# A change to a kernel

A Trainium2 kernel in Tile for eight cores. Each change is traced through the code before it is run; then its result is given, and at the end why.

## The inputs

From the reference program:

~~~python
kernel_name = 'mk_seq_postln_d1_jaxref_r8_0e9e3f'
~~~

The reference program's inputs, by name, type and shape, before any split over the cores:

~~~text
L0_attn_x: bfloat16 [4, 1024, 256]
L0_attn_Wq: bfloat16 [256, 2048]
L0_attn_Wk: bfloat16 [256, 512]
L0_attn_Wv: bfloat16 [256, 512]
L0_attn_Wo: bfloat16 [2048, 256]
L0_ffn_gate_w: bfloat16 [8, 256]
L0_ffn_w_up: bfloat16 [704, 256]
L0_ffn_w_gate: bfloat16 [704, 256]
L0_ffn_w_down: bfloat16 [256, 704]
L0_ffn_up_A: bfloat16 [8, 16, 256]
L0_ffn_up_B: bfloat16 [8, 704, 16]
L0_ffn_gate_A: bfloat16 [8, 16, 256]
L0_ffn_gate_B: bfloat16 [8, 704, 16]
L0_ffn_down_A: bfloat16 [8, 16, 704]
L0_ffn_down_B: bfloat16 [8, 256, 16]
~~~

## The kernel

This version passes the check below.

~~~python
from contextlib import ExitStack
import ml_dtypes
import numpy as np
import concourse.bass as bass
import concourse.tile as tile
from concourse import mybir
BF = mybir.dt.bfloat16
F32 = mybir.dt.float32
U32 = mybir.dt.uint32
H16 = mybir.dt.float16
ACT = mybir.ActivationFunctionType
ALU = mybir.AluOpType
AX = mybir.AxisListType
EN = mybir.EngineType
SCALE = 1.0 / float(np.sqrt(128.0))
NEG = -1e30
EPS = 1e-5
def input_shard_spec():
    return {"L0_attn_x": (("core_a", "core_b"), None, None)}
def _masks():
    r = np.arange(128)[:, None] % 64
    j = np.arange(64)[None, :]
    cur = np.where(j <= r, 0.0, NEG)
    prev = np.where(j > r, 0.0, NEG)
    none = np.full((128, 64), NEG)
    even = np.concatenate([cur, prev], 1)
    odd = np.concatenate([prev, cur], 1)
    first = np.concatenate([cur, none], 1)
    norm = np.concatenate([even, even, odd, odd], 1)
    firsts = np.concatenate([np.concatenate([first, first, odd, odd], 1), norm], 0)
    return norm.astype(ml_dtypes.bfloat16), firsts.astype(ml_dtypes.bfloat16)
def kernel(tc, ins, outs):
    nc = tc.nc
    x = ins["L0_attn_x"][0]
    Wq, Wk, Wv, Wo = (ins["L0_attn_" + n] for n in ("Wq", "Wk", "Wv", "Wo"))
    g = lambda n: ins["L0_ffn_" + n]
    out = outs[0][:, :, :].flatten_outer_dims()
    pid = nc.partition_id()
    par = pid % 2
    norm, firsts = _masks()
    c_mask = nc.inline_tensor(norm, name="c_mask")
    c_first = nc.inline_tensor(firsts, name="c_first")
    c_ident = nc.inline_tensor(np.eye(128).astype(ml_dtypes.bfloat16), name="c_ident")
    c_ident2 = nc.inline_tensor(np.tile(np.eye(64), (2, 2)).astype(ml_dtypes.bfloat16), name="c_ident2")
    c_identh = nc.inline_tensor(np.eye(128).astype(np.float16), name="c_identh")
    c_identf = nc.inline_tensor(np.eye(128).astype(np.float32), name="c_identf")
    c_iota = nc.inline_tensor(np.tile((np.arange(128) // 16)[None, :], (128, 1)).astype(np.float16), name="c_iota")
    osel = np.zeros((8, 2, 8), np.float32)
    for p in range(8):
        osel[p, :, p ^ 1] = 1.0
    c_osel = nc.inline_tensor(osel.reshape(16, 8), name="c_osel")
    groups = [list(range(8))]
    with ExitStack() as es:
        P1 = es.enter_context(tc.tile_pool(name="p1", bufs=1))
        W = es.enter_context(tc.tile_pool(name="work", bufs=2))
        W3 = es.enter_context(tc.tile_pool(name="work3", bufs=3))
        PB = es.enter_context(tc.tile_pool(name="psb", bufs=2, space=bass.MemoryType.PSUM))
        PS = es.enter_context(tc.tile_pool(name="pss", bufs=4, space=bass.MemoryType.PSUM))
        def big():
            return PB.tile([128, 1024], F32, name="big", tag="big")
        def small(dt=F32):
            return PS.tile([128, 512 if dt == F32 else 1024], dt, name="small" + str(dt)[-4:], tag="small")
        es.enter_context(tc.manual_schedule(engines={EN.PE, EN.Activation, EN.DVE, EN.Pool}))
        xs = P1.tile([128, 5, 256], BF, name="xs")
        ident = P1.tile([128, 128], BF, name="ident")
        ident2 = P1.tile([128, 128], BF, name="ident2")
        wk = P1.tile([128, 2, 512], BF, name="wk")
        wq = P1.tile([128, 2, 2048], BF, name="wq")
        wv = P1.tile([128, 2, 512], BF, name="wv")
        maskf = P1.tile([128, 512], BF, name="maskf")
        mask = P1.tile([128, 512], BF, name="mask")
        identh = P1.tile([128, 128], H16, name="identh")
        warm = P1.tile([128, 512], BF, name="warm")
        nc.vector.memset(warm[:], 0.0)
        tiny = P1.tile([128, 1], F32, name="tiny")
        nc.vector.memset(tiny[:], 0.0)
        Wr = lambda w: w.rearrange("(c p) n -> p c n", p=128)
        nc.sync.dma_start(out=xs[:, 0, :], in_=x[384:512, :])
        nc.scalar.dma_start(out=ident[:], in_=c_ident[:, :])
        nc.sync.dma_start(out=xs[:, 1:5, :], in_=x[bass.ds(par * 512, 512), :].rearrange("(t p) d -> p t d", p=128))
        nc.scalar.dma_start(out=wk[:], in_=Wr(Wk[:, :]))
        nc.scalar.dma_start(out=wq[:, :, 0:512], in_=Wr(Wq[:, 0:512]))
        nc.scalar.activation(out=tiny[:], in_=tiny[:], func=ACT.Exp)
        nc.sync.dma_start(out=maskf[:], in_=c_first[bass.ds(par * 128, 128), :])
        nc.sync.dma_start(out=ident2[:], in_=c_ident2[:, :])
        nc.sync.dma_start(out=wq[:, :, 512:1024], in_=Wr(Wq[:, 512:1024]))
        nc.sync.dma_start(out=wv[:], in_=Wr(Wv[:, :]))
        nc.sync.dma_start(out=mask[:], in_=c_mask[:, :])
        nc.sync.dma_start(out=wq[:, :, 1024:1536], in_=Wr(Wq[:, 1024:1536]))
        nc.sync.dma_start(out=identh[:], in_=c_identh[:, :])
        nc.sync.dma_start(out=wq[:, :, 1536:2048], in_=Wr(Wq[:, 1536:2048]))
        ubs = P1.tile([64, 8, 11, 16], BF, name="ubs")
        gbs = P1.tile([64, 8, 11, 16], BF, name="gbs")
        for t, n in ((ubs, "up_B"), (gbs, "gate_B")):
            nc.sync.dma_start(out=t[:].rearrange("p e l r -> p e (l r)"),
                              in_=g(n).rearrange("e (p l) r -> p e (l r)", l=11))
        dbs = P1.tile([64, 8, 4, 16], BF, name="dbs")
        nc.sync.dma_start(out=dbs[:].rearrange("p e l r -> p e (l r)"),
                          in_=g("down_B").rearrange("e (p l) r -> p e (l r)", l=4))
        wo = P1.tile([128, 16, 256], BF, name="wo")
        nc.sync.dma_start(out=wo[:], in_=Wo[:, :].rearrange("(h p) n -> p h n", p=128))
        gws = P1.tile([8, 256], BF, name="gws")
        nc.sync.dma_start(out=gws[:], in_=g("gate_w")[:, :])
        wds = P1.tile([128, 3, 64], BF, name="wds")
        nc.sync.dma_start(out=wds[:, 0:2, :], in_=g("w_down")[:, 640:704].rearrange("(c p) h -> p c h", p=128))
        nc.sync.dma_start(out=wds[:, 2, :], in_=g("down_A").rearrange("e r h -> (e r) h")[:, 640:704])
        identf = P1.tile([128, 128], F32, name="identf")
        nc.sync.dma_start(out=identf[:], in_=c_identf[:, :])
        iota = P1.tile([128, 128], H16, name="iota")
        nc.sync.dma_start(out=iota[:], in_=c_iota[:, :])
        oselt = P1.tile([2, 8], F32, name="oselt")
        nc.sync.dma_start(out=oselt[:], in_=c_osel[bass.ds(pid * 2, 2), :])
        mhalf = P1.tile([128, 4], F32, name="mhalf")
        nc.gpsimd.memset(mhalf[:], -0.5)
        eb9 = P1.tile([2, 1], F32, name="eb9")
        nc.gpsimd.memset(eb9[:], float(np.e))
        def evac(e, o, i):
            if e == "a":
                nc.scalar.copy(out=o, in_=i)
            else:
                nc.vector.tensor_copy(out=o, in_=i)
        mm = nc.tensor.matmul
        wps = big()
        for _ in range(8):
            mm(wps[:, 0:512], warm[:, 0:128], warm[:], start=True, stop=True, skip_group_check=True)
        xT = P1.tile([128, 2, 640], BF, name="xT")
        for c in range(2):
            ps = small(BF)
            for t in range(5):
                nc.tensor.transpose(ps[:, t * 128:(t + 1) * 128], xs[:, t, c * 128:(c + 1) * 128], ident[:])
            evac("av"[c], xT[:, c, :], ps[:, 0:640])
        kT = P1.tile([128, 4, 832], H16, name="kT")
        vA = P1.tile([128, 4, 512], H16, name="vA")
        vB = P1.tile([128, 4, 512], H16, name="vB")
        qT = P1.tile([128, 4, 8, 4, 64], H16, name="qT")
        def kproj(h):
            def f(e):
                ps = small()
                for c in range(2):
                    mm(ps[:], wk[:, c, h * 128:(h + 1) * 128], xT[:, c, 128:640], start=c == 0, stop=c == 1)
                pv = ps[:].rearrange("p (m a j) -> p m a j", m=4, a=2)
                evac("a", kT[:, h, 0:256].rearrange("p (m j) -> p m j", m=4), pv[:, :, 0, :])
                evac("v", kT[:, h, 320:576].rearrange("p (m j) -> p m j", m=4), pv[:, :, 1, :])
            return f
        def khalo(e):
            ps = small()
            for h in range(4):
                for c in range(2):
                    mm(ps[:, h * 64:(h + 1) * 64], wk[:, c, h * 128:(h + 1) * 128], xT[:, c, 64:128],
                       start=c == 0, stop=c == 1)
            evac(e, kT[:, :, 256:320], ps[:, 0:256].rearrange("p (h j) -> p h j", h=4))
        def kpair(h, n):
            if n % 2 == 0:
                o, st = (n // 2) * 64, 256
            else:
                o, st = ((n - 1) // 2) * 64, 320
            return kT[:, h, o:o + 2 * st].rearrange("p (a b) -> p a b", a=2)[:, :, 0:64]
        def vproj(m):
            def f(e):
                ps = small()
                for c in range(2):
                    mm(ps[:], xT[:, c, (m + 1) * 128:(m + 2) * 128], wv[:, c, :], start=c == 0, stop=c == 1)
                if m >= 0:
                    evac(e, vA[:, m, :], ps[:])
                    nc.gpsimd.tensor_copy(out=vB[0:64, m, :], in_=vA[0:64, m, :])
                    if m < 3:
                        nc.gpsimd.tensor_copy(out=vB[64:128, m + 1, :], in_=vA[64:128, m, :])
                else:
                    evac(e, vB[64:128, 0, :], ps[64:128, :])
            return f
        def qproj(h, r):
            def f(e):
                hq = h * 4 + r
                ps = small()
                for c in range(2):
                    mm(ps[:], wq[:, c, hq * 128:(hq + 1) * 128], xT[:, c, 128:640], start=c == 0, stop=c == 1)
                o, i = qT[:, h, :, r, :], ps[:].rearrange("p (n j) -> p n j", n=8)
                if e == "a":
                    nc.scalar.mul(out=o, in_=i, mul=SCALE)
                else:
                    nc.vector.tensor_scalar(out=o, in0=i, scalar1=SCALE, scalar2=None, op0=ALU.mult)
            return f
        wuT = P1.tile([128, 2, 704], BF, name="wuT")
        wgT = P1.tile([128, 2, 704], BF, name="wgT")
        wdT = P1.tile([128, 6, 256], BF, name="wdT")
        daT = P1.tile([128, 6, 128], BF, name="daT")
        ubT = P1.tile([128, 704], BF, name="ubT")
        gbT = P1.tile([128, 704], BF, name="gbT")
        dbT = P1.tile([128, 256], BF, name="dbT")
        aaT = P1.tile([128, 2, 2, 128], BF, name="aaT")
        gwT = P1.tile([128, 2, 8], BF, name="gwT")
        nc.sync.dma_start_transpose(out=wuT[:], in_=g("w_up")[:, :])
        nc.sync.dma_start_transpose(out=wgT[:], in_=g("w_gate")[:, :])
        for i, n in enumerate(("up_A", "gate_A")):
            nc.sync.dma_start_transpose(out=aaT[:, i, :, :], in_=g(n).rearrange("e r h -> (e r) h"))
        nc.sync.dma_start_transpose(out=wdT[:, 0:5, :], in_=g("w_down")[:, 0:640])
        nc.sync.dma_start_transpose(out=daT[:, 0:5, :], in_=g("down_A").rearrange("e r h -> (e r) h")[:, 0:640])
        def prep_d(e):
            ps = small(BF)
            for o in (0, 64):
                for c in range(3):
                    nc.tensor.transpose(ps[o:o + 64, c * 128:(c + 1) * 128], wds[:, c, :], ident[:])
            evac(e, wdT[:, 5, :], ps[:, 0:256])
            evac(e, daT[:, 5, :], ps[:, 256:384])
        srs = {}
        def prep_b0(s, d, L):
            sr = P1.tile([64, L, 8, 16], BF, name="sr" + d.name)
            nc.gpsimd.tensor_copy(out=sr[:].rearrange("p l e r -> p e l r"), in_=s[:])
            srs[d.name] = sr
        def prep_b(d, L):
            def f(e):
                sr = srs[d.name]
                ps = small(BF)
                for l in range(L):
                    nc.tensor.transpose(ps[:, l * 64:(l + 1) * 64], sr[:, l, :, :].rearrange("p e r -> p (e r)"), ident[0:64, 0:64])
                evac(e, d[:].rearrange("p (q l) -> p q l", l=L), ps[:, 0:L * 64].rearrange("p (l q) -> p q l", l=L))
            return f
        def prep_g(e):
            ps = small(BF)
            for c in range(2):
                nc.tensor.transpose(ps[:, c * 8:(c + 1) * 8], gws[:, c * 128:(c + 1) * 128], ident[0:8, 0:8])
            evac(e, gwT[:], ps[:, 0:16].rearrange("p (c e) -> p c e", c=2))
        aT = P1.tile([128, 16, 512], H16, name="aT")
        units = [(hf, h) for hf in range(2) for h in range(4)]
        St, Nm, Ex, Sm, Pn_, PT_, O_ = ({} for _ in range(7))
        def att_s(u):
            hf, h = units[u]
            S = St[u] = big()
            for b in range(2):
                mk = maskf if (hf == 0 and b == 0) else mask
                hb = slice(b * 64, (b + 1) * 64)
                mm(S[:, b * 512:(b + 1) * 512], ident2[hb, :], mk[hb, :], start=True, stop=True, skip_group_check=True)
            for t in range(8):
                n, rp = hf * 4 + t // 2, t % 2
                mm(S[:, t * 128:(t + 1) * 128].rearrange("p (a b) -> p a b", a=2),
                   qT[:, h, n, rp * 2:rp * 2 + 2, :].rearrange("p a b -> p (a b)"),
                   kpair(h, n), start=False, stop=True, skip_group_check=True)
        def att_r(u):
            nm = Nm[u] = W3.tile([128, 8], F32, name="nm")
            nc.vector.tensor_reduce(out=nm[:], in_=St[u][:].rearrange("p (t k) -> p t k", t=8), axis=AX.X, op=ALU.max, negate=True)
        def att_x(u, a, b):
            if a == 0:
                Ex[u] = W3.tile([128, 8, 128], H16, name="Pt")
                Sm[u] = W3.tile([128, 8], F32, name="sm")
            for t in range(a, b):
                nc.scalar.activation(out=Ex[u][:, t, :], in_=St[u][:, t * 128:(t + 1) * 128], func=ACT.Exp,
                                     bias=Nm[u][:, t:t + 1], scale=1.0, accum_out=Sm[u][:, t:t + 1])
        def att_n(u, split=8):
            rc = W3.tile([128, 8], F32, name="rc")
            Pn = Pn_[u] = W3.tile([128, 8, 128], H16, name="Pn")
            nc.vector.reciprocal(out=rc[:], in_=Sm[u][:])
            for eng, ts in ((nc.gpsimd, slice(8 - split, 8)), (nc.vector, slice(0, 8 - split))):
                w = ts.stop - ts.start
                if w:
                    eng.tensor_tensor(out=Pn[:, ts, :], in0=Ex[u][:, ts, :],
                                      in1=rc[:, ts].unsqueeze(2).to_broadcast([128, w, 128]), op=ALU.mult)
        def att_t(u):
            pp = PT_[u] = small(H16)
            for t in range(8):
                nc.tensor.transpose(pp[:, t * 128:(t + 1) * 128], Pn_[u][:, t, :], identh[:])
        def att_e(u):
            pp = PT_[u]
            PT = PT_[u] = W3.tile([128, 4, 256], H16, name="PT")
            nc.vector.tensor_copy(out=PT[:].rearrange("p a b -> p (a b)"), in_=pp[:])
        def att_v(u):
            hf, h = units[u]
            O_[u] = [small() for _ in range(2)]
            for b in range(2):
                for i in range(2):
                    n = hf * 4 + b * 2 + i
                    v = vA[:, (n - 1) // 2, :] if n % 2 else vB[:, n // 2, :]
                    mm(O_[u][b][:, i * 256:(i + 1) * 256], v[:, h * 128:(h + 1) * 128], PT_[u][:, b * 2 + i, :], start=True, stop=True)
        def att_g(u, es_="av"):
            hf, h = units[u]
            for b in range(2):
                n0 = hf * 4 + b * 2
                evac(es_[b], aT[:, h * 4:(h + 1) * 4, n0 * 64:(n0 + 2) * 64].rearrange("p r (n j) -> p n r j", n=2),
                     O_[u][b][:].rearrange("p (n r j) -> p n r j", n=2, r=4))
        yh = P1.tile([128, 4, 256], H16, name="yh")
        yT = P1.tile([128, 2, 512], H16, name="yT")
        mT = P1.tile([128, 2, 512], H16, name="mT")
        md = P1.tile([128, 512], H16, name="md")
        m8 = P1.tile([128, 4, 8], F32, name="m8")
        lmx = P1.tile([2, 2], F32, name="lmx")
        both = P1.tile([2, 2, 2], F32, name="both")
        ones2 = P1.tile([2, 128], F32, name="ones2")
        nc.vector.memset(ones2[:], 1.0)
        ones1 = P1.tile([128, 1], F32, name="ones1")
        nc.vector.memset(ones1[:], 1.0)
        eb8 = P1.tile([128, 8], F32, name="eb8")
        nc.gpsimd.memset(eb8[:], float(np.e))
        eP = P1.tile([128, 4, 2], F32, name="eP")
        z = P1.tile([128, 2, 2, 512], BF, name="z")
        st = {}
        def ln_s(tag, r):
            n = r.shape[1]
            bs = W.tile([128, n, 6], F32, name="bs" + tag)
            for t in range(n):
                nc.vector.bn_stats(out=bs[:, t, :], in_=r[:, t, :])
            return bs
        def ln_t(tag, bs):
            n = bs.shape[1]
            ag = W.tile([128, n, 2], F32, name="ag" + tag)
            for t in range(n):
                nc.vector.bn_aggr(out=ag[:, t, :], in_=bs[:, t, :])
            ve = W.tile([128, n], F32, name="ve" + tag)
            nc.vector.tensor_scalar(out=ve[:], in0=ag[:, :, 1], scalar1=EPS, scalar2=None, op0=ALU.add)
            rs = W.tile([128, n], F32, name="rs" + tag)
            nc.gpsimd.tensor_tensor(out=rs[:], in0=ve[:], in1=mhalf[:, 0:n], op=ALU.pow)
            return ag, rs
        def ln_b(r, ag, rs, o, t):
            nc.vector.tensor_scalar(out=o, in0=r[:, t, :], scalar1=ag[:, t, 0:1], scalar2=rs[:, t:t + 1],
                                    op0=ALU.subtract, op1=ALU.mult)
        def wo_p(p, a, b):
            if a == 0:
                st["wo", p] = small()
            ps = st["wo", p]
            for hq in range(a, b):
                for t in range(2):
                    ts = slice((p * 2 + t) * 128, (p * 2 + t + 1) * 128)
                    mm(ps[:, t * 256:(t + 1) * 256], aT[:, hq, ts], wo[:, hq, :], start=hq == 0 and t == 0, stop=hq == 15,
                       skip_group_check=True)
        def post_a(p):
            r = W.tile([128, 2, 256], F32, name="r1")
            nc.vector.tensor_tensor(out=r[:], in0=st["wo", p][:].rearrange("p (t d) -> p t d", t=2),
                                    in1=xs[:, p * 2 + 1:p * 2 + 3, :], op=ALU.add)
            st["ln", p] = r
        def post_a1(p):
            st["bs", p] = ln_s("1", st["ln", p])
        def post_a2(p):
            st["ln", p] = (st["ln", p], *ln_t("1", st["bs", p]))
        def post_b(p):
            for t in range(2):
                ln_b(*st["ln", p], yh[:, p * 2 + t, :], t)
        def post_c(p):
            ps = small(H16)
            for t in range(2):
                for c in range(2):
                    nc.tensor.transpose(ps[:, c * 256 + t * 128:c * 256 + (t + 1) * 128], yh[:, p * 2 + t, c * 128:(c + 1) * 128], identh[:])
            nc.scalar.copy(out=yT[:, :, p * 256:(p + 1) * 256], in_=ps[:, 0:512].rearrange("p (c j) -> p c j", c=2))
        def post_d0(p):
            ps = st["lg", p] = small()
            for t in range(2):
                ts = slice((p * 2 + t) * 128, (p * 2 + t + 1) * 128)
                for c in range(2):
                    mm(ps[:, t * 8:(t + 1) * 8], yT[:, c, ts], gwT[:, c, :], start=c == 0, stop=c == 1)
        def post_d(p):
            ps = st["lg", p]
            i8 = W.tile([128, 2, 8], U32, name="i8")
            lg = ps[:, 0:16].rearrange("p (t e) -> p t e", t=2)
            for t in range(2):
                nc.vector.max(out=m8[:, p * 2 + t, :], in_=lg[:, t, :])
            for t in range(2):
                nc.vector.max_index(out=i8[:, t, :], in_max=m8[:, p * 2 + t, :], in_values=lg[:, t, :])
            idf = W.tile([128, 2, 2], F32, name="idf")
            nc.vector.tensor_copy(out=idf[:], in_=i8[:, :, 0:2])
            oh = W.tile([128, 4, 128], H16, name="oh")
            for t in range(2):
                for k in range(2):
                    nc.vector.tensor_scalar(out=oh[:, k * 2 + t, :], in0=iota[:], scalar1=idf[:, t, k:k + 1], scalar2=2.0,
                                            op0=ALU.is_equal, op1=ALU.mult)
            st["oh", p] = oh
        def post_e(p):
            oh = st["oh", p]
            hs = slice(p * 256, (p + 1) * 256)
            sm = small()
            ps, pt = sm[:, 0:256].bitcast(H16), sm[:, 256:512]
            for i in range(4):
                nc.tensor.transpose(ps[:, i * 128:(i + 1) * 128], oh[:, i, :], identh[:])
            for t in range(2):
                nc.tensor.transpose(pt[0:2, t * 128:(t + 1) * 128], m8[:, p * 2 + t, 0:2], identf[:])
            nc.scalar.copy(out=mT[:, :, hs], in_=ps[:, 0:512].rearrange("p (k j) -> p k j", k=2))
            nc.vector.tensor_tensor(out=md[:, hs], in0=mT[:, 1, hs], in1=mT[:, 0, hs], op=ALU.subtract)
            st["pt", p] = pt
        def post_m(p):
            nc.vector.tensor_reduce(out=lmx[:, p:p + 1], in_=st["pt", p][0:2, 0:256], axis=AX.X, op=ALU.max)
        def post_z0(p):
            hs = slice(p * 256, (p + 1) * 256)
            ps = st["z", p] = small()
            for i in range(2):
                for c in range(2):
                    mm(ps[:, i * 256:(i + 1) * 256], aaT[:, i, c, :], yT[:, c, hs], start=c == 0, stop=c == 1)
        def post_z(p):
            hs = slice(p * 256, (p + 1) * 256)
            pv = st["z", p][:].rearrange("p (i j) -> p i j", i=2)
            for k, m in enumerate((mT[:, 0, hs], md[:, hs])):
                nc.vector.tensor_tensor(out=z[:, :, k, hs], in0=pv, in1=m.unsqueeze(1).to_broadcast([128, 2, 256]), op=ALU.mult)
        hT = P1.tile([128, 2, 2, 5, 256], BF, name="hT")
        hl = P1.tile([128, 2, 256], BF, name="hl")
        cP = P1.tile([128, 4, 2], F32, name="cP")
        ug = {}
        def up0(p, g, part=(0, 1)):
            hs = slice(p * 256, (p + 1) * 256)
            if 0 in part:
                if g < 2:
                    t = big()
                    ug[p, g] = (t[:, 0:512], t[:, 512:1024])
                else:
                    ug[p, g] = (small()[:, :], small()[:, :])
            for i in part:
                o, wT = ug[p, g][i], (wuT, wgT)[i]
                for jj in range(2):
                    j = g * 2 + jj
                    oo = o[:, jj * 256:(jj + 1) * 256]
                    for c in range(2):
                        if j < 5:
                            mm(oo, wT[:, c, j * 128:(j + 1) * 128], yT[:, c, hs], start=c == 0 and jj == 0, stop=c == 1, skip_group_check=True)
                        else:
                            for k in range(2):
                                mm(oo[k * 64:(k + 1) * 64, :], wT[:, c, 640:704], yT[:, c, hs], start=False, stop=c == 1, skip_group_check=True)
        def up0z(p, g):
            hs = slice(p * 256, (p + 1) * 256)
            for i, bT in enumerate((ubT, gbT)):
                o = ug[p, g][i]
                for jj in range(2):
                    j = g * 2 + jj
                    oo = o[:, jj * 256:(jj + 1) * 256]
                    if j < 5:
                        mm(oo, bT[:, j * 128:(j + 1) * 128], z[:, i, 0, hs], start=False, stop=True, skip_group_check=True)
                    else:
                        for k in range(2):
                            mm(oo[k * 64:(k + 1) * 64, :], bT[:, 640:704], z[:, i, 0, hs], start=False, stop=True, skip_group_check=True)
                        mm(oo[64:128, :], bT[:, 640:704], z[:, i, 1, hs], start=False, stop=True, skip_group_check=True)
        def up1(p, g):
            hs = slice(p * 256, (p + 1) * 256)
            for i, bT in enumerate((ubT, gbT)):
                for jj in range(2 if g < 2 else 1):
                    j = g * 2 + jj
                    mm(ug[p, g][i][:, jj * 256:(jj + 1) * 256], bT[:, j * 128:(j + 1) * 128], z[:, i, 1, hs],
                       start=False, stop=True, skip_group_check=True)
        def act(p, g, k):
            u, gg = ug[p, g]
            n = 256 if (g == 2 and k == 1) else 512
            su = W3.tile([128, 512], BF, name="su")
            nc.scalar.activation(out=su[:, 0:n], in_=u[:, 0:n], func=ACT.Silu)
            if g < 2:
                nc.vector.tensor_tensor(out=hT[:, p, k, g * 2:g * 2 + 2, :].rearrange("p a b -> p (a b)"), in0=gg, in1=su[:], op=ALU.mult)
            else:
                nc.vector.tensor_tensor(out=hT[:, p, k, 4, :], in0=gg[:, 0:256], in1=su[:, 0:256], op=ALU.mult)
                if k == 0:
                    nc.vector.tensor_tensor(out=hl[:, p, :], in0=gg[:, 256:512], in1=su[:, 256:512], op=ALU.mult)
        zk = P1.tile([128, 2, 2, 256], BF, name="zk")
        def down_a(p):
            hs = slice(p * 256, (p + 1) * 256)
            da = [small() for _ in range(2)]
            for k in range(2):
                for j in range(5):
                    mm(da[k][:, 0:256], daT[:, j, :], hT[:, p, k, j, :], start=j == 0, stop=False)
            for k in range(2):
                mm(da[k][:, 0:256], daT[k * 64:(k + 1) * 64, 5, :], hl[k * 64:(k + 1) * 64, p, :], start=False, stop=True)
            for k in range(2):
                nc.vector.tensor_tensor(out=zk[:, p, k, :], in0=da[k][:, 0:256], in1=mT[:, k, hs], op=ALU.mult)
        def down_b(p, t):
            ps = st["dn", p, t] = [small() for _ in range(2)]
            ts = slice(t * 128, (t + 1) * 128)
            for k in range(2):
                for j in range(5):
                    mm(ps[k][:, 0:256], hT[:, p, k, j, ts], wdT[:, j, :], start=j == 0, stop=False)
            for k in range(2):
                mm(ps[k][:, 0:256], hl[k * 64:(k + 1) * 64, p, ts], wdT[k * 64:(k + 1) * 64, 5, :], start=False, stop=False)
            for k in range(2):
                mm(ps[k][:, 0:256], zk[:, p, k, ts], dbT[:], start=False, stop=True)
        def down_c(p, t):
            ps = st["dn", p, t]
            tt = p * 2 + t
            r = W.tile([128, 1, 256], F32, name="r2")
            nc.vector.scalar_tensor_tensor(out=r[:, 0, :], in0=ps[1][:, 0:256], scalar=cP[:, tt, 1:2], in1=yh[:, tt, :], op0=ALU.mult, op1=ALU.add)
            nc.vector.scalar_tensor_tensor(out=r[:, 0, :], in0=ps[0][:, 0:256], scalar=cP[:, tt, 0:1], in1=r[:, 0, :], op0=ALU.mult, op1=ALU.add)
            st["l2", p, t] = (r, *ln_t("2", ln_s("2", r)))
        kproj(0)("a")
        khalo("v")
        for r in range(4):
            qproj(0, r)("av"[r % 2])
        att_s(0)
        att_r(0)
        kproj(1)("a")
        att_x(0, 0, 2)
        qproj(1, 0)("v")
        qproj(1, 1)("a")
        att_x(0, 2, 5)
        qproj(1, 2)("v")
        qproj(1, 3)("v")
        fill = [vproj(-1), vproj(0), vproj(1), kproj(2)] + [qproj(2, r) for r in range(4)]
        fill += [vproj(2), vproj(3), kproj(3)] + [qproj(3, r) for r in range(4)]
        fill += [prep_g, prep_b(ubT, 11), prep_b(gbT, 11), prep_b(dbT, 4), prep_d]
        def nf(e):
            if fill:
                fill.pop(0)(e)
        for i in range(8):
            if i > 1:
                att_t(i - 2)
            if i > 0:
                att_n(i - 1, {1: 2, 6: 4}.get(i, 8))
            if i > 1:
                att_e(i - 2)
            if i < 7:
                att_s(i + 1)
                att_r(i + 1)
            att_x(i, 5 if i == 0 else 0, 8 if i == 0 else 3)
            if i < 2:
                nf("v")
                nf("a")
            if i == 6:
                post_a(0)
                post_a1(0)
            if i == 7:
                post_a2(0)
            if i > 0:
                att_x(i, 3, 8)
            if i > 1:
                att_v(i - 2)
            if i == 7:
                post_b(0)
                post_c(0)
            if i > 1:
                att_g(i - 2, "aa" if i > 5 else "av")
            if i == 4:
                wo_p(0, 0, 8)
            if i == 5:
                wo_p(0, 8, 12)
                wo_p(0, 12, 16)
            if i == 7:
                wo_p(1, 0, 4)
                post_d0(0)
            if i < 2:
                nf("v")
                nf("a")
                nf("v")
                nf("a")
                nf("v")
                if i == 0:
                    nf("a")
            else:
                nf("v")
            if i == 2:
                prep_b0(ubs, ubT, 11)
            if i == 3:
                prep_b0(gbs, gbT, 11)
                prep_b0(dbs, dbT, 4)
        att_t(6)
        att_n(7, 4)
        att_e(6)
        nc.scalar.activation(out=tiny[:], in_=tiny[:], func=ACT.Silu)
        post_d(0)
        post_z0(0)
        wo_p(1, 4, 8)
        att_v(6)
        att_g(6, "aa")
        att_t(7)
        att_e(7)
        post_e(0)
        up0(0, 0, (0,))
        att_v(7)
        att_g(7, "aa")
        post_z(0)
        post_m(0)
        wo_p(1, 8, 12)
        up0(0, 0, (1,))
        up0z(0, 0)
        wo_p(1, 12, 16)
        post_a(1)
        post_a1(1)
        post_a2(1)
        act(0, 0, 0)
        up0(0, 1)
        up0z(0, 1)
        post_b(1)
        post_c(1)
        act(0, 1, 0)
        up1(0, 0)
        up0(0, 2, (0,))
        post_d0(1)
        post_d(1)
        act(0, 0, 1)
        up0(0, 2, (1,))
        post_z0(1)
        up1(0, 1)
        post_e(1)
        act(0, 1, 1)
        up0z(0, 2)
        post_z(1)
        act(0, 2, 0)
        post_m(1)
        up0(1, 0)
        up1(0, 2)
        act(0, 2, 1)
        def bcast2(v, o):
            dg = W.tile([2, 2], F32, name="dg")
            nc.vector.tensor_scalar(out=dg[:], in0=identf[0:2, 0:2], scalar1=v, scalar2=None, op0=ALU.mult)
            mm(o, ones2[:], dg[:], start=True, stop=True)
        nc.vector.tensor_tensor(out=both[:, 0, 0:1], in0=lmx[:, 0:1], in1=lmx[:, 1:2], op=ALU.max)
        ps = small()
        bcast2(both[:, 0, 0:1], ps[:, 0:2])
        up0z(1, 0)
        dP = P1.tile([128, 4, 2], F32, name="dP")
        nc.vector.tensor_tensor(out=dP[:], in0=m8[:, :, 0:2], in1=ps[:, 0:2].unsqueeze(1).to_broadcast([128, 4, 2]), op=ALU.subtract)
        nc.gpsimd.tensor_tensor(out=eP[:].rearrange("p t k -> p (t k)"), in0=eb8[:], in1=dP[:].rearrange("p t k -> p (t k)"), op=ALU.pow)
        act(1, 0, 0)
        up0(1, 1)
        up0z(1, 1)
        ps = small()
        for t in range(4):
            mm(ps[0:2, 0:1], eP[:, t, :], ones1[:], start=t == 0, stop=t == 3)
        nc.vector.tensor_copy(out=both[:, 0, 1:2], in_=ps[0:2, 0:1])
        every = P1.tile([2, 8, 2], F32, name="every")
        with tc.collective(replica_groups=groups, shared_outs=[every[:]], sems=1) as cc:
            (recv,) = cc.sems
            cc.remote_dma_broadcast_einops(every[:], both[:, 0, :], remote_sem=recv, repeat="R p f -> S p R f")
            act(1, 1, 0)
            down_a(0)
            up1(1, 0)
            act(1, 0, 1)
            up0(1, 2)
            up0z(1, 2)
            act(1, 2, 0)
            up1(1, 1)
            act(1, 1, 1)
            cc.wait_inc(recv, 16, acquire=[every[:]])
        ot = P1.tile([2, 2, 8], F32, name="ot")
        nc.vector.tensor_tensor(out=ot[:], in0=every[:].rearrange("p r f -> p f r"), in1=oselt[:].unsqueeze(1).to_broadcast([2, 2, 8]), op=ALU.mult)
        nc.vector.tensor_reduce(out=both[:, 1, :], in_=ot[:], axis=AX.X, op=ALU.add)
        dm = P1.tile([2, 1], F32, name="dm")
        nc.vector.tensor_scalar(out=dm[:], in0=both[:, 1, 0:1], scalar1=both[:, 0, 0:1], scalar2=80.0, op0=ALU.subtract, op1=ALU.min)
        fe = P1.tile([2, 1], F32, name="fe")
        nc.gpsimd.tensor_tensor(out=fe[:], in0=eb9[:], in1=dm[:], op=ALU.pow)
        up1(1, 2)
        act(1, 2, 1)
        tot = P1.tile([2, 1], F32, name="tot")
        nc.vector.scalar_tensor_tensor(out=tot[:], in0=both[:, 1, 1:2], scalar=fe[:], in1=both[:, 0, 1:2], op0=ALU.mult, op1=ALU.add)
        cf = P1.tile([2, 1], F32, name="cf")
        nc.vector.reciprocal(out=cf[:], in_=tot[:])
        mine = [P1.tile([128, 256], BF, name="mine%d" % t) for t in range(4)]
        allo = [P1.tile([128, 8, 256], BF, name="allo%d" % t) for t in range(4)]
        with tc.collective(replica_groups=groups, shared_outs=[a[:] for a in allo], sems=4) as cc:
            def send(p, t):
                tt = p * 2 + t
                ln_b(*st["l2", p, t], mine[tt][:], 0)
                cc.remote_dma_broadcast_einops(allo[tt][:], mine[tt][:], remote_sem=cc.sems[tt], repeat="R p f -> S p R f")
            down_b(0, 0)
            ps = small()
            bcast2(cf[:], ps[:, 0:2])
            nc.vector.tensor_tensor(out=cP[:], in0=eP[:], in1=ps[:, 0:2].unsqueeze(1).to_broadcast([128, 4, 2]), op=ALU.mult)
            down_c(0, 0)
            down_b(0, 1)
            down_c(0, 1)
            send(0, 0)
            down_a(1)
            send(0, 1)
            down_b(1, 0)
            down_c(1, 0)
            down_b(1, 1)
            down_c(1, 1)
            send(1, 0)
            send(1, 1)
            for tt in range(4):
                cc.wait_inc(cc.sems[tt], 16, acquire=[allo[tt][:]])
                nc.sync.dma_start(out=out[:, :].rearrange("(r t p) d -> t p r d", r=8, t=4)[tt], in_=allo[tt][:])
~~~

## The check

Each version is built for the chip and then run in the instruction-level simulator with its race detector on. The run must end, and the outputs must be finite and agree with the reference within bounds. A version can fail by a data race, a semaphore race, a deadlock, NaN or inf, wrong values, a read of memory that it has not written, or a refusal by the build. The simulator fills memory that was never written with NaN and refuses most reads of bytes that still belong to an earlier tile. Tile gives a tile its slot at its first write; tiles of one tag take their slots in the order in which the code first writes them, while other ready work may be reordered; a deadlock over slots is found when the kernel is built.

## Change 1, to the kernel above

~~~diff
--- before.py
+++ after.py
@@ -489,8 +489,10 @@
         for i in range(8):
             if i > 1:
                 att_t(i - 2)
+            if i == 7:
+                post_a2(0)
             if i > 0:
-                att_n(i - 1, {1: 2, 6: 4}.get(i, 8))
+                att_n(i - 1, {1: 2, 6: 4, 7: 4}.get(i, 8))
             if i > 1:
                 att_e(i - 2)
             if i < 7:
@@ -503,25 +505,16 @@
             if i == 6:
                 post_a(0)
                 post_a1(0)
-            if i == 7:
-                post_a2(0)
             if i > 0:
                 att_x(i, 3, 8)
             if i > 1:
                 att_v(i - 2)
-            if i == 7:
-                post_b(0)
-                post_c(0)
-            if i > 1:
                 att_g(i - 2, "aa" if i > 5 else "av")
             if i == 4:
                 wo_p(0, 0, 8)
             if i == 5:
                 wo_p(0, 8, 12)
                 wo_p(0, 12, 16)
-            if i == 7:
-                wo_p(1, 0, 4)
-                post_d0(0)
             if i < 2:
                 nf("v")
                 nf("a")
@@ -537,30 +530,35 @@
             if i == 3:
                 prep_b0(gbs, gbT, 11)
                 prep_b0(dbs, dbT, 4)
+        while fill:
+            nf("a")
+        post_b(0)
         att_t(6)
         att_n(7, 4)
         att_e(6)
-        nc.scalar.activation(out=tiny[:], in_=tiny[:], func=ACT.Silu)
-        post_d(0)
-        post_z0(0)
-        wo_p(1, 4, 8)
+        wo_p(1, 0, 4)
+        post_c(0)
         att_v(6)
         att_g(6, "aa")
         att_t(7)
         att_e(7)
-        post_e(0)
-        up0(0, 0, (0,))
+        post_d0(0)
+        post_d(0)
+        wo_p(1, 4, 8)
         att_v(7)
         att_g(7, "aa")
+        post_z0(0)
+        up0(0, 0, (0,))
+        post_e(0)
+        nc.scalar.activation(out=tiny[:], in_=tiny[:], func=ACT.Silu)
+        wo_p(1, 8, 12)
         post_z(0)
-        post_m(0)
-        wo_p(1, 8, 12)
-        up0(0, 0, (1,))
-        up0z(0, 0)
         wo_p(1, 12, 16)
         post_a(1)
         post_a1(1)
         post_a2(1)
+        up0(0, 0, (1,))
+        up0z(0, 0)
         act(0, 0, 0)
         up0(0, 1)
         up0z(0, 1)
@@ -576,28 +574,34 @@
         post_z0(1)
         up1(0, 1)
         post_e(1)
+        post_z(1)
         act(0, 1, 1)
         up0z(0, 2)
-        post_z(1)
         act(0, 2, 0)
+        up0(1, 0)
+        up0z(1, 0)
+        post_m(0)
         post_m(1)
-        up0(1, 0)
-        up1(0, 2)
-        act(0, 2, 1)
         def bcast2(v, o):
             dg = W.tile([2, 2], F32, name="dg")
             nc.vector.tensor_scalar(out=dg[:], in0=identf[0:2, 0:2], scalar1=v, scalar2=None, op0=ALU.mult)
             mm(o, ones2[:], dg[:], start=True, stop=True)
         nc.vector.tensor_tensor(out=both[:, 0, 0:1], in0=lmx[:, 0:1], in1=lmx[:, 1:2], op=ALU.max)
+        up1(0, 2)
+        act(0, 2, 1)
         ps = small()
         bcast2(both[:, 0, 0:1], ps[:, 0:2])
-        up0z(1, 0)
+        act(1, 0, 0)
+        up0(1, 1)
+        up0z(1, 1)
         dP = P1.tile([128, 4, 2], F32, name="dP")
         nc.vector.tensor_tensor(out=dP[:], in0=m8[:, :, 0:2], in1=ps[:, 0:2].unsqueeze(1).to_broadcast([128, 4, 2]), op=ALU.subtract)
         nc.gpsimd.tensor_tensor(out=eP[:].rearrange("p t k -> p (t k)"), in0=eb8[:], in1=dP[:].rearrange("p t k -> p (t k)"), op=ALU.pow)
-        act(1, 0, 0)
-        up0(1, 1)
-        up0z(1, 1)
+        act(1, 1, 0)
+        up1(1, 0)
+        act(1, 0, 1)
+        up0(1, 2)
+        up0z(1, 2)
         ps = small()
         for t in range(4):
             mm(ps[0:2, 0:1], eP[:, t, :], ones1[:], start=t == 0, stop=t == 3)
@@ -606,15 +610,12 @@
         with tc.collective(replica_groups=groups, shared_outs=[every[:]], sems=1) as cc:
             (recv,) = cc.sems
             cc.remote_dma_broadcast_einops(every[:], both[:, 0, :], remote_sem=recv, repeat="R p f -> S p R f")
-            act(1, 1, 0)
-            down_a(0)
-            up1(1, 0)
-            act(1, 0, 1)
-            up0(1, 2)
-            up0z(1, 2)
             act(1, 2, 0)
             up1(1, 1)
             act(1, 1, 1)
+            up1(1, 2)
+            act(1, 2, 1)
+            down_a(0)
             cc.wait_inc(recv, 16, acquire=[every[:]])
         ot = P1.tile([2, 2, 8], F32, name="ot")
         nc.vector.tensor_tensor(out=ot[:], in0=every[:].rearrange("p r f -> p f r"), in1=oselt[:].unsqueeze(1).to_broadcast([2, 2, 8]), op=ALU.mult)
@@ -623,8 +624,6 @@
         nc.vector.tensor_scalar(out=dm[:], in0=both[:, 1, 0:1], scalar1=both[:, 0, 0:1], scalar2=80.0, op0=ALU.subtract, op1=ALU.min)
         fe = P1.tile([2, 1], F32, name="fe")
         nc.gpsimd.tensor_tensor(out=fe[:], in0=eb9[:], in1=dm[:], op=ALU.pow)
-        up1(1, 2)
-        act(1, 2, 1)
         tot = P1.tile([2, 1], F32, name="tot")
         nc.vector.scalar_tensor_tensor(out=tot[:], in0=both[:, 1, 1:2], scalar=fe[:], in1=both[:, 0, 1:2], op0=ALU.mult, op1=ALU.add)
         cf = P1.tile([2, 1], F32, name="cf")
~~~

### Trace

1. Hunks in diff order.
 - Loop, top: `post_a2(0)` moves ahead of `att_n(6)`, whose split goes from 8 to 4; touches `ag1`, `rs1`, `Pn`.
 - Loop, rest: `post_b(0)`, `post_c(0)`, `wo_p(1, 0, 4)` and `post_d0(0)` leave i == 7.
 - After the loop: `while fill`, then the unit 6 and 7 tail interleaved with `wo_p(1, …)`, `post_c(0)`, `post_d0(0)`, `post_d(0)`, `post_z0(0)`, `post_e(0)`, `post_z(0)`; `post_m(0)` leaves this place. Tag "small" and `tiny` are touched.
 - Next: `post_z(1)` moves right behind `post_e(1)`; `post_m(0)` reappears just before `post_m(1)`, after `up0(1, 0)` and `up0z(1, 0)`.
 - Softmax statistics: `act(1, 0, 0)`, `up0(1, 1)`, `up1(1, 0)`, `up0(1, 2)` move ahead of the sums; tags "big" and "small".
 - First collective: `down_a(0)` goes last; `up1(1, 2)` and `act(1, 2, 1)` come inside. Semaphore `recv` is unchanged.

2. PSUM budget. "big" is [128, 1024] F32, 4 KiB a partition, two banks, `bufs=2`: four banks. "small" is 2 KiB, one bank, `bufs=4`: four banks. The Trainium skill's PSUM page gives eight banks, so both pools exactly fill it. Order is fixed by `tc.manual_schedule(engines={EN.PE, EN.Activation, EN.DVE, EN.Pool})`, so a slot whose last reader stands later in an engine's order can hold up an earlier first write.

3. Does `while fill: nf("a")` do new work? `fill` has 8 + 7 + 5 = 20 entries. Trip i=0 takes 2 + 6 = 8, i=1 takes 2 + 5 = 7, and i=2 to 6 take one each: 20. At i=7 the list is empty, so the `while` emits nothing. `prep_g` runs at i=2, `prep_b(ubT)` at i=3 after `prep_b0` at the end of i=2, and `prep_d` at i=6. All weights exist before use.

4. `att_n(6)` with split 4: Pool writes `slice(4, 8)`, DVE writes `slice(0, 4)`, disjoint and together all eight; `att_n(7, 4)` already has this form. `post_a2(0)` reads `st["bs", 0]`, written by `post_a1(0)` at i=6. `post_b(0)` after the loop reads the triple that `post_a2(0)` stored. Closed.

5. Are the `aT` rows for `wo_p(1)` ready? It reads columns 256 to 511, from units 4 to 7. `wo_p(1, 0, 4)` needs unit 4 and `wo_p(1, 4, 8)` unit 5, copied at i=6 and i=7. `wo_p(1, 8, 12)` follows `att_g(6)`; `wo_p(1, 12, 16)` follows `att_g(7)`. `post_c(0)` follows `post_b(0)`, and `post_d0(0)` follows `post_c(0)`, so `yT` is written first.

6. Live "small" tiles in the tail, counted by last reader in code order. After the loop: none.
 - `att_t(6)` 1, freed by `att_e(6)`.
 - `wo_p(1, 0, 4)`: wo1, held until `post_a(1)`.
 - `post_c(0)`: 2, back to 1.
 - `att_v(6)`: 3, back to 1. `att_t(7)`: 2, back to 1.
 - `post_d0(0)`: 2; `post_d(0)` frees it. `att_v(7)`: 3, back to 1.
 - `post_z0(0)`: z0, 2. `post_e(0)`: sm0, 3.
 - `post_z(0)` frees z0 and `post_a(1)` frees wo1.
 sm0 stays live: `pt` is `sm[:, 256:512]`, stored in `st["pt", 0]`, and its reader is `nc.vector.tensor_reduce(out=lmx[:, p:p + 1], in_=st["pt", p][0:2, 0:256]…)` in `post_m(0)`. That call now stands much later. So 1 is live here, where the earlier version had 0.

7. Continuing with sm0 held.
 - `post_c(1)`: 2, back to 1.
 - `up0(0, 2, (0,))` creates two tiles and writes the first: sm0, u02; 2.
 - `post_d0(1)`: 3; `post_d(1)` frees it: 2.
 - `up0(0, 2, (1,))` writes g02: 3.
 - `post_z0(1)` writes z1: 4. All four slots are taken: sm0, u02, g02, z1.
 - `up1(0, 1)` allocates nothing.
 - `post_e(1)`: `sm = small()`, first written by `nc.tensor.transpose(ps[:, i * 128:(i + 1) * 128], oh[:, i, :], identh[:])`. A fifth slot is needed.

8. Can any of the four be freed before that transpose?
 - u02 and g02 are read last by `act(0, 2, 1)`, after `up1(0, 2)`, whose PE matmuls come after `post_e(1)`. `up0z(0, 2)` is also later on PE. Not free.
 - z1 is read by `post_z(1)` on DVE, as `pv` against `mT[:, 0, hs]` and `md[:, hs]`. For p = 1 those are written by `post_e(1)`'s `nc.scalar.copy(out=mT…)` and by the subtraction after it, both depending on the blocked transposes. Not free.
 - sm0 is read last by `post_m(0)`. On DVE this comes after `post_e(1)`'s `md` subtraction, `post_z(1)`, and the multiplies of `act(0, 1, 1)` and `act(0, 2, 0)`. The `md` subtraction waits on `mT`, which waits on the transposes, which wait on the slot. Not free.
 This is a cycle: PE transpose → slot of sm0 → `post_m(0)` on DVE → `md` on DVE → ACT copy → PE transpose.

9. Was this count feasible before, as a test of the method? There `post_m(0)` followed `post_z(0)`, well before. At `post_e(1)` the live set was u02, g02, z1 and sm1: exactly four. The method agrees with the passing code, and the delayed `post_m(0)` adds precisely the one tile that does not fit.

10. Could `post_m(0)` be hoisted by the scheduler? Its inputs are ready early, and unlisted work may be reordered. DVE, however, is in the `manual_schedule` set, and the code relies on its written order there. Moving `post_z(1)` up does not help, as it still follows `post_e(1)` and needs its `mT`.

11. "big" tag: `up0(1, 0)` takes the slot of ug(0,0), last read by `act(0, 0, 1)`, which is earlier. `up0(1, 1)` takes that of ug(0,1), last read by `act(0, 1, 1)`, also earlier. Closed.

12. Remaining places. `up0z(1, 0)` follows `post_z(1)`, so `z` is written. `lmx` is reduced by both `post_m` calls before the max. In the collective, `both[:, 0, :]` is complete before the broadcast, and `wait_inc(recv, 16…)` still precedes the read of `every`. `down_a(0)` needs `hT` and `hl` of p = 0, completed by `act(0, 2, 1)`. Its two smalls come after `act(1, 2, 1)` frees ug(1,2). No further fault.

13. Weighing: the only fault found is the fifth "small" tile at `post_e(1)` against `bufs=4`. It is certain under the stated engine order and independent of data or timing. The slot cycle should be found while the kernel is built, so the forecast is a deadlock.

Verdict before the run: it deadlocks (chance of passing: 4 in 100).

### Result

The version deadlocked.

~~~text
concourse.bass_interp.DeadlockException: Deadlock detected!
Tile smallat32_994 (needed by I-995, InstMatmult from kernel.py::369) is waiting for a slot of tag 'small' of pool 'pss' (bufs=4); all of that tag's slots are held by smallat32_872, smallat32_951, smallat32_952, smallat32_985.
If the tiles on a line above must be live at the same time, raise bufs= for their tag or give some of them another tag.
Core 0, ins I-996, InstMatmult from kernel.py::369 deadlocked waiting for instruction I-995, InstMatmult from kernel.py::369 to start in instruction I-996
Core 0, ins I-997, InstMatmult from kernel.py::369 deadlocked waiting for instruction I-996, InstMatmult from kernel.py::369 to start in instruction I-997
Core 0, ins I-999, InstMatmult from kernel.py::371 deadlocked waiting for instruction I-995, InstMatmult from kernel.py::369 to start in instruction I-999
Core 0, ins I-999, InstMatmult from kernel.py::371 deadlocked waiting for instruction I-997, InstMatmult from kernel.py::369 to start in instruction I-999
Core 0, ins I-999, InstMatmult from kernel.py::371 deadlocked waiting for instruction I-998, InstMatmult from kernels/tile_own_9
~~~

## Trying a fix

Steps 7 and 8 found it. I-995 at line 369 is `post_e(1)`'s transpose; of the holders, smallat32_872 fits sm0, 951 and 952 u02 and g02, 985 z1. The message's end is cut. Only sm0 is retained needlessly: `post_m(0)` must precede `post_e(1)`.

~~~diff
--- before.py
+++ after.py
@@ -554,4 +554,5 @@
         wo_p(1, 8, 12)
         post_z(0)
+        post_m(0)
         wo_p(1, 12, 16)
         post_a(1)
@@ -581,5 +582,4 @@
         up0(1, 0)
         up0z(1, 0)
-        post_m(0)
         post_m(1)
         def bcast2(v, o):
~~~

With `post_m(0)` behind `post_z(0)`, sm0 is released before `post_e(1)`, where u02, g02, z1 and sm1 fill exactly four slots. `post_z(1)` then frees z1 and `post_m(1)` frees sm1 before the next small tile. The reduction needs only `pt`, already written by `post_e(0)`. Later counts stay at four or below: the bcast2 tile, the sums tile and ug(1,2) make at most four. The remaining risk is a fault in the reordered collective part that the build never reached. Chance of passing: 91 in 100.

The patched version passed the check.

The pass confirms that releasing sm0 before `post_e(1)` cures the fault and that nothing behind it fails the check; the patched version was not run on a chip. It gives up only the later place of `post_m(0)`. "`post_m(0)` must precede `post_e(1)`" is too strong: by count, both parts of `up0(0, 2, …)` could instead follow `post_e(1)`, leaving sm0, z1 and the new tile there. No run tested that.

## Why change 1 failed

The rule is the code's: the tag "small" has `bufs=4`, and the engines named in `tc.manual_schedule` keep their written order, so a slot is released only when its tile's last reader can run there.

Before the change `post_m(0)` stood right behind `post_z(0)`. The tile that `st["pt", p] = pt` retains was therefore released well before `post_e(1)` needed a slot.

On a chip. The build stops while the instructions are being ordered, so no program exists and nothing reaches a chip.

The trace in hindsight. Steps 6 to 8 decided it, and step 9's count of four for the passing kernel holds.

Step 1 is false where it says "`act(1, 0, 0)`, `up0(1, 1)`, `up1(1, 0)`, `up0(1, 2)` move ahead of the sums": the first two already stood ahead of the `eP` sum matmuls and move ahead of the `dP` subtraction. Nothing later rests on it.

The failing result settles step 10's doubt: `post_m(0)` was not hoisted. The pass of the patched version bears out step 12's "No further fault" for the check.

To carry over. When a call that last reads a retained tile is moved later under a manual schedule, recount the live tiles of its tag at each first write it now crosses, and check whether the delayed reader itself waits behind the blocked write.
